# A change to a kernel

A Trainium2 kernel in raw Bass. Each change is traced through the code before it is run; then its result is given, and at the end why.

## The inputs

From the reference program:

~~~python
kernel_name = 'mk_flamingo_gated_d2_seqx_r8_b441f3'
~~~

The reference program's inputs, by name, type and shape:

~~~text
x: float32 [64, 128, 128]
ctx_1024: float32 [64, 77, 128]
mask_Bx1xSxS2_if1: int32 [64, 1, 128, 77]
mask_BxS2_ff1: float32 [64, 77]
g_xattn: float32 [2]
g_ffn: float32 [2]
L0_xattn_Wv: float32 [128, 128]
L0_xattn_Wk: float32 [128, 128]
L0_xattn_Wq: float32 [128, 128]
L0_xattn_Wo: float32 [128, 128]
L0_xattn_bo: float32 [128]
L0_ffn_router_w: float32 [128, 8]
L0_ffn_up_w: float32 [8, 128, 512]
L0_ffn_down_w: float32 [8, 512, 128]
L1_xattn_Wq: float32 [128, 128]
L1_xattn_bq: float32 [128]
L1_xattn_Wk: float32 [128, 128]
L1_xattn_bk: float32 [128]
L1_xattn_Wv: float32 [128, 128]
L1_xattn_bv: float32 [128]
L1_xattn_Wo: float32 [128, 128]
L1_xattn_bo: float32 [128]
L1_ffn_rw1: float32 [128, 512]
L1_ffn_rb1: float32 [512]
L1_ffn_rw2: float32 [512, 8]
L1_ffn_rb2: float32 [8]
L1_ffn_W1: float32 [8, 128, 512]
L1_ffn_b1: float32 [8, 512]
L1_ffn_W2: float32 [8, 512, 128]
L1_ffn_b2: float32 [8, 128]
~~~

## The kernel

This version passes the check below. Parts that the changes do not touch are left out, as marked.

~~~python
from contextlib import ExitStack
import numpy as np
import concourse.bass as bass
from concourse import mybir
F32 = mybir.dt.float32
F16 = mybir.dt.float16
BF16 = mybir.dt.bfloat16
I32 = mybir.dt.int32
ALU = mybir.AluOpType
ACT = mybir.ActivationFunctionType
AX = mybir.AxisListType.X
B, S, D = 64, 128, 128
K2 = 77
H, HD = 16, 8
G = 4
E, HID = 8, 512
C = HID // 128
TB = 4
NBLK = B // TB
TOK = TB * S
TOPK = (4, 2)
CAP = B * S + TOK
TILES = tuple(-(-(k * B * S // TOK + E - 1) // 2) * 2 for k in TOPK)
MAXT = max(TILES)
FREE = 320
INV = 1.0 / np.sqrt(np.float32(HD))
PEN0 = float(-1e20 * INV)
FMIN = float(np.finfo(np.float32).min)
EPS = 1e-5
BQ, BK, BV, BO1, BO0, B2, RB2 = 0, 512, 1024, 1152, 1280, 1408, 1408 + E * D
NBIAS = RB2 + E
C_ID, C_NQ, C_NK, C_SEL, C_UP, C_LOW, C_HALF, C_EPS = 0, 128, 129, 130, 133, 197, 261, 265
C_TRI = C_EPS + TB
C_K = C_TRI + 128
C_J = C_K + TOPK[0] * E
C_TAU = C_J + B * S // TOK
C_ROW0 = C_TAU + MAXT
NCONST = C_ROW0 + E
def wait(eng, sem, value):
    if isinstance(value, int) and value <= 0:
        return
    eng.wait_ge(sem, value)
def loaded(i, p):
    return 8 * (i - p) + 16
def flamingo(nc, x, ctx_in, mask0, mask1, gates_in, consts, wq, wk, wv, wo, biases, small, weights, out, xs, ys):
    with ExitStack() as ctx:
        def sb(name, shape, dt):
            return ctx.enter_context(nc.sbuf_tensor(name, shape, dt))
        def sem(name):
            return ctx.enter_context(nc.semaphore(name))
        made = {}
        def shared_sem(name):
            if name not in made:
                made[name] = sem(name)
            return made[name]
        x_all = sb("x_all", [128, B, D], F32)
# ... lines 57 to 85 left out
        xn = sb("xn", [128, 2, D], F32)
# ... lines 87 to 95 left out
        NP, NPT = H * K2, H * 128
# ... lines 97 to 102 left out
        xn4 = sb("xn4", [128, TB, D], F32)
        hr_hl = sb("hr_hl", [128, 2, C, 128], F16)
# ... lines 105 to 111 left out
        xsc = wide[:, 10 * TOK:11 * TOK].rearrange("p (b d) -> p b d", b=TB)
        bias_f = wide[0:3, 0:3 * NBIAS].rearrange("p (a n) -> p a n", a=3)
        h32 = sb("h32", [128, C, TOK], F32)
# ... lines 115 to 118 left out
        rank = sb("rank", [128, TB, E], F32)
        lmax = sb("lmax", [128, TB], F32)
        lsum = sb("lsum", [128, TB], F32)
        gate = sb("gate", [128, TB, E], F32)
        sel_bf = sb("sel_bf", [128, TB + 1, E], BF16)
        row_end = sb("row_end", [128, E], F32)
        pos = sb("pos", [128, TB, E], F32)
        is_k = sb("is_k", [128, TB, TOPK[0], E], F32)
        pick = sb("pick", [128, TB, TOPK[0], E], F32)
        pick2 = sb("pick2", [128, TB, TOPK[0], E], F32)
        idx_f = sb("idx_f", [128, TB, TOPK[0]], F32)
        idx4 = sb("idx4", [128, TB, TOPK[0]], I32)
        row_all = sb("row_all", [128, B, TOPK[0]], F32)
        idx_all = sb("idx_all", [128, B, TOPK[0]], I32)
        y_off = wide[:, 11 * TOK + 2 * MAXT * E:11 * TOK + 2 * MAXT * E + B * TOPK[0]].rearrange("p (b k) -> p b k", b=B)
        junk = sb("junk", [128, 1], F32)
        spare = sb("spare", [128, 10], F32)
        idx_g = sb("idx_g", [128, 8 // min(TOPK), TOPK[0]], I32)
        gk_all = sb("gk_all", [128, B, TOPK[0]], F32)
        t_cnt = sb("t_cnt", [128, E], F32)
        t_gt = sb("t_gt", [128, E, B * S // TOK], F32)
        t_n = sb("t_n", [128, E], F32)
        t_low = sb("t_low", [1, E, E], F32)
        t_first = sb("t_first", [1, E], F32)
        t_last = sb("t_last", [1, 1], F32)
# ... lines 144 to 150 left out
        ps_s = ctx.enter_context(nc.psum_tensor("ps_s", [128, 4, 512], F32))
        ps_a = ctx.enter_context(nc.psum_tensor("ps_a", [128, 512], F32))
        ps_b = ctx.enter_context(nc.psum_tensor("ps_b", [128, 512], F32))
        ps_6 = ctx.enter_context(nc.psum_tensor("ps_6", [128, 512], F32))
        ps_7 = ctx.enter_context(nc.psum_tensor("ps_7", [128, 512], F32))
        ident = cst[:, C_ID:C_ID + 128]
        def carry_waits(k):
            nc.gpsimd.tensor_tensor(spare[:, k:k + 1], cst[:, C_EPS:C_EPS + 1], cst[:, C_EPS:C_EPS + 1], ALU.add)
# ... lines 159 to 163 left out
        def setup_sp(sp):
            sp.dma_start(cst[:, :], consts).then_inc(m["setup_ld"], 16)
            sp.dma_start(tg[:, :], gates_in.partition_broadcast(128)).then_inc(m["setup_ld"], 16)
            sp.dma_start(wq_s[:, :, :, :], wq).then_inc(m["setup_ld"], 16)
            sp.dma_start(wk_s[:, :, :, :], wk).then_inc(m["setup_ld"], 16)
            sp.dma_start(wv_s[:, :, :], wv).then_inc(m["setup_ld"], 16)
            sp.dma_start(wo_s[:, :, :], wo).then_inc(m["setup_ld"], 16)
            sp.dma_start(bias_f[:, 0, :], biases).then_inc(m["setup_ld"], 16)
            sp.dma_start(pen_f[:, 0, :], mask1).then_inc(m["setup_ld"], 16)
            sp.dma_start(small_w[:, :], small).then_inc(m["setup_ld"], 16)
        NLD = 16 * 9
# ... lines 175 to 180 left out
        def setup_pool(pool):
            nc.gpsimd.memset(v_s[:, :, :, :], 0.0).then_inc(m["setup_chain"], 1)
            nc.gpsimd.memset(ones_all[:, :], 0.0).then_inc(m["setup_chain"], 1)
            nc.gpsimd.memset(pen1[:, :, :], 0.0).then_inc(m["const_ok"], 1)
            nc.gpsimd.memset(full_bf[:, :], 1.0).then_inc(m["const_ok"], 1)
            nc.gpsimd.memset(sel_bf[:, TB, :], 0.0).then_inc(m["const_ok"], 1)
            pool.wait_ge(m["setup_chain"], 2)
            nc.gpsimd.memset(ones_bf[:, :], 1.0).then_inc(m["const_ok"], 1)
            nc.gpsimd.memset(v_s[:, :, :, HD:HD + 1], 1.0).then_inc(m["const_ok"], 1)
            pool.wait_ge(m["setup_ld"], NLD)
            nc.gpsimd.tensor_copy(ident_bf[:, :], ident).then_inc(m["const_ok"], 1)
            nc.gpsimd.tensor_copy(tri_bf[:, :], cst[:, C_TRI:C_TRI + 128]).then_inc(m["const_ok"], 1)
        def setup_act(act):
            act.wait_ge(m["setup_ld"], NLD)
            nc.scalar.activation(tg[:, :], tg[:, :], ACT.Tanh).then_inc(m["const_ok"], 1)
        def parts(dve, v, chain):
            mask = -65536
            for k in range(1, 3):
                chain(nc.vector.tensor_single_scalar(v[:, k].bitcast(I32), v[:, 0].bitcast(I32), mask, op=ALU.bitwise_and))
                chain(nc.vector.tensor_tensor(v[:, 0], v[:, 0], v[:, k], ALU.subtract))
            chain(nc.vector.tensor_copy(v[:, 3], v[:, 0]))
        def setup_dve(dve):
            count = [0]
            chain_sem = m["bias_ok"]
            def chain(ins):
                count[0] += 1
                ins.then_inc(chain_sem, 1)
                dve.wait_ge(chain_sem, count[0])
            dve.wait_ge(m["setup_ld"], NLD)
            nc.vector.tensor_scalar(wq_s[:, :, :, :], wq_s[:, :, :, :], float(INV), None, ALU.mult).then_inc(m["const_ok"], 1)
            v, part, kept = bias_f[:, 0], bias_f[:, 1], bias_f[:, 2]
            sel = cst[0:3, C_SEL:C_SEL + 3]
# ... lines 213 to 228 left out
        BIAS_STEPS = 8 + 2 + 5 + 1 + 6
        NCONST_OK = 9
        def pen_sp(sp):
            sp.wait_ge(m["bias_ok"], BIAS_STEPS)
            sp.wait_ge(m["const_ok"], NCONST_OK)
            for k in range(3):
                sp.dma_start(pen1[k:k + 1, :, :], pen_parts[:, k, :]).then_inc(m["pen_moved"], 16)
        def attention(layer):
            o = layer * B
            n = ("x_ld0", "x_ld1", "ctx_ld0", "ctx_ld1", "mask_ld0", "mask_ld1", "pen", "st1", "st2", "st3", "st4", "xn", "xct", "xct_ev", "q", "q_hi", "q_st",
                 "kv", "v_ev", "k_hi", "k_st", "s", "mx", "sd", "p", "pt0", "pt1", "pt2", "pt3", "pe0", "pe1", "pe2", "pe3",
                 "u", "u_ev", "ut", "rden", "an", "a_t", "at_ev", "o", "x_new")
            s = {k: shared_sem("a_" + k) for k in n}
            neg_q, neg_k = cst[:, C_NQ:C_NQ + 1], cst[:, C_NK:C_NK + 1]
            K = TOPK[layer]
            CHAIN = 13 if layer else 9
            PLACE = 14 if layer else 11
            rn = ("st", "st2", "st3", "st4", "xn", "xt", "hi", "lo", "hid", "h_ev", "h_hi", "h_lo", "l", "lg", "lmax", "sub", "exp",
                  "cmp", "cmq", "cms", "rank", "sel", "prod", "sum", "rec", "gate", "pos", "pos_ev", "end", "is_k", "pick", "idx_f", "idx", "gk", "xsc", "sorted",
                  "idx_g", "combined", "g_ld0", "g_ld1", "w_ld", "w_hi", "w_lo")
            z = {k: shared_sem("r_" + k) for k in rn}
            OR = layer * NBLK
            def xct_of(i):
                return i + 1
            def on(i):
                return not isinstance(i, int) or o <= i < o + B
            def block_on(r):
                return not isinstance(r, int) or OR <= r < OR + NBLK
            def due(r, b, step):
                return b == step % TB and block_on(r - step // TB)
            def sorted_count(R):
                return 16 * TB * (K * (R - OR) + layer * TOPK[0] * NBLK)
            def steps(eng, f):
                for r in (0, 1, 2):
                    for b in range(TB):
                        f(eng, OR + r, b)
                with eng.Fori(OR + 3, OR + NBLK - 1) as r:
                    for b in range(TB):
                        f(eng, r, b)
                for r in (NBLK - 1, NBLK, NBLK + 1, NBLK + 2):
                    for b in range(TB):
                        f(eng, OR + r, b)
            def load(sp, i, p):
                if layer == 0:
                    wait(sp, s["st1"], i - 1)
                    sp.dma_start(x_all[:, bass.ds(i - o, 1), :], x[bass.ds(i - o, 1), :, :].rearrange("b s d -> s b d")).then_inc(s[f"x_ld{p}"], 16)
                wait(sp, s["xct"], xct_of(i - 2))
                sp.dma_start(ctx_s[:, p, :], ctx_in[bass.ds(i - o, 1), :, :].rearrange("b s d -> s (b d)")).then_inc(s[f"ctx_ld{p}"], 16)
                if layer == 0:
                    wait(sp, s["pen"], i - 1)
                    sp.dma_start(mask_s[:, p, :], mask0[bass.ds(i - o, 1), 0, :, :].rearrange("b s k -> s (b k)")).then_inc(s[f"mask_ld{p}"], 16)
            def sp_prog(sp):
                if layer == 0:
                    setup_sp(sp)
                else:
                    sp.wait_ge(m["phase_end"], 2 * 4)
                load(sp, o, 0)
                load(sp, o + 1, 1)
                if layer == 0:
                    pen_sp(sp)
                with sp.Fori(o + 2, o + B - 1, 2) as i:
                    load(sp, i, 0)
                    load(sp, i + 1, 1)
            def pool_batch(pool, i, p):
                if layer == 0:
                    wait(pool, s[f"mask_ld{p}"], loaded(i, p))
                    wait(pool, s["s"], i - 1)
                wait(pool, s["st2"], i + 1)
                nc.gpsimd.tensor_tensor(rstd[:, p, :], mv[:, p, 1:2], cst[:, C_EPS:C_EPS + 1], ALU.add).then_inc(s["st3"], 1)
                if layer == 0:
                    nc.gpsimd.tensor_scalar(pen0[:, p, :], mask_s[:, p, :], 0, PEN0, ALU.is_equal, ALU.mult).then_inc(s["pen"], 1)
                wait(pool, s["st3"], i + 1)
                nc.gpsimd.tensor_tensor(rstd[:, p, :], rstd[:, p, :], cst[:, C_HALF:C_HALF + 1], ALU.pow).then_inc(s["st4"], 1)
            def pool_step(pool, r, b):
                i = r * TB + b
                if b == 2 and block_on(r - 1):
                    R = r - 1
                    pool.wait_ge(z["st2"], R + 1)
                    nc.gpsimd.tensor_tensor(rs4[:, :, 0], mv4[:, :, 1], cst[:, C_EPS:C_EPS + TB], ALU.add).then_inc(z["st3"], 1)
                    pool.wait_ge(z["st3"], R + 1)
                    nc.gpsimd.tensor_tensor(rs4[:, :, 0], rs4[:, :, 0], cst[:, C_HALF:C_HALF + TB], ALU.pow).then_inc(z["st4"], 1)
                if on(i + 2):
                    pool_batch(pool, i + 2, b % 2)
                if layer and on(i + 4):
                    gather(pool, i + 4, b % 2)
                for b_ in range(TB):
                    step = PLACE + (0 if layer else b_)
                    if due(r, b, step):
                        R = r - step // TB
                        if b_ == 0:
                            pool.wait_ge(z["xsc"], R + 1)
                            pool.wait_ge(z["idx"], R + 1)
                            carry_waits(6 + R % 4 if isinstance(R, int) else 1)
                        for k in range(K):
                            nc.gpsimd.indirect_dma_start(xs, bass.IndirectOffsetOnAxis(ap=idx4[:, b_, k:k + 1], axis=0),
                                                         xsc[:, b_, :], None).then_inc(z["sorted"], 16)
            def gather(pool, j, p):
                wait(pool, z["combined"], TOPK[0] * (j - o - 1))
                carry_waits(2)
                nc.gpsimd.tensor_copy(idx_g[:, p:p + 1, :], idx_all[:, bass.ds(j - o, 1), :]).then_inc(z["idx_g"], 1)
                pool.wait_ge(z["idx_g"], j - o + 1)
                carry_waits(3)
                for k in range(TOPK[0]):
                    nc.gpsimd.indirect_dma_start(yg[:, p * TOPK[0] + k, :], None, ys,
                                                 bass.IndirectOffsetOnAxis(ap=idx_g[:, p, k:k + 1], axis=0)).then_inc(z[f"g_ld{p}"], 16)
            def pool_prog(pool):
                if layer == 0:
                    setup_pool(pool)
                else:
                    pool.wait_ge(m["phase_end"], 2 * 4)
                    pool.wait_ge(shared_sem("f_y_st"), 16 * TILES[0])
                    for j in range(4):
                        gather(pool, o + j, j % 2)
                pool_batch(pool, o, 0)
                pool_batch(pool, o + 1, 1)
                steps(pool, pool_step)
                phase_end(pool)
            def next_transposes(pe, i, p):
                pe.wait_ge(s["xn"], i + 1)
                pe.wait_ge(s[f"ctx_ld{p}"], loaded(i, p))
                nc.tensor.transpose(ps_7[:, 0:128], xn[:, p, :], ident)
                return nc.tensor.transpose(ps_7[:, 128:128 + K2], ctx_s[:, p, :], ident[0:K2, 0:K2])
            def prob_transposes(j, sem_):
                ps = (ps_a, ps_b)[j % 2]
                for g in range(G):
                    mm = nc.tensor.transpose(ps[0:K2, g * 128:(g + 1) * 128], p_s[:, j, g, :], ident)
                mm.then_inc(sem_, 1)
            def token_transposes(pe, R):
                pe.wait_ge(z["xn"], R + 1)
                for b in range(TB):
                    mm = nc.tensor.transpose(ps_a[:, b * 128:(b + 1) * 128], xn4[:, b, :], ident)
                mm.then_inc(z["xt"], 1)
            def router_hidden(pe, R, b):
                for c in range(C):
                    for k, (a, w) in enumerate(((0, 0), (1, 0), (0, 1))):
                        mm = nc.tensor.matmul(ps_b[:, c * 128:(c + 1) * 128], rw1_hl[:, w, c * 128:(c + 1) * 128],
                                              xt_hl[:, a, b * 128:(b + 1) * 128], start=k == 0, stop=k == 2)
                mm.then_inc(z["hid"], 1)
# ... lines 367 to 379 left out
            def place(pe, R, i):
                pe.wait_ge(z["sel"], R + 1)
                if on(i + 1):
                    pe.wait_ge(s["xct_ev"], xct_of(i + 1))
                else:
                    pe.wait_ge(s["x_new"], min(i - 2, o + B))
                nc.tensor.matmul(ps_7[:, 0:(TB + 1) * E], tri_bf[:, :], sel_bf[:, :, :].rearrange("p b e -> p (b e)"), start=True, stop=True)
                for b_ in range(TB):
                    mm = nc.tensor.matmul(ps_7[:, (b_ + 1) * E:(TB + 1) * E].rearrange("p (b e) -> p b e", e=E), full_bf[:, :],
                                          sel_bf[:, b_:b_ + 1, :].broadcast_to([128, TB - b_, E]),
                                          start=False, stop=True, skip_group_check=True)
                mm.then_inc(z["pos"], 1)
            def pe_step(pe, r, b):
# ... lines 393 to 465 left out
                for b_ in range(TB):
                    step = 9 + b_ if layer else 8
                    if due(r, b, step):
                        R = r - step // TB
# ... lines 470 to 496 left out
            def pe_prog(pe):
                if layer == 0:
                    pe.wait_ge(m["setup_ld"], NLD)
                    pe.wait_ge(m["const_ok"], NCONST_OK)
                    pe.wait_ge(m["bias_ok"], BIAS_STEPS)
                else:
                    pe.wait_ge(m["pen_moved"], 48)
                    pe.wait_ge(m["phase_end"], 2 * 4)
                next_transposes(pe, o, 0).then_inc(s["xct"], 1)
                steps(pe, pe_step)
                phase_end(pe)
            def evacuate_transposes(act, i, p):
                act.wait_ge(s["xct"], xct_of(i))
                nc.scalar.activation(xc_t[:, p, :], ps_7[:, 0:128 + K2], ACT.Copy).then_inc(s["xct_ev"], 1)
            def router_relu(act, R, b):
                act.wait_ge(z["hid"], R * TB - o + b + 1)
                wait(act, z["h_lo"], R * TB - o + b)
                for c in range(C):
                    ins = nc.scalar.activation(h32[:, c, 0:128], ps_b[:, c * 128:(c + 1) * 128], ACT.Relu, bias=rb1_f[:, c:c + 1])
                ins.then_inc(z["h_ev"], 1)
            def load_weights(act, r):
                act.dma_start(stage[:, :], weights[layer, bass.ds(r - OR, 1), :, :].rearrange("e d n -> d (e n)")).then_inc(z["w_ld"], 16)
            def act_step(act, r, b):
                i = r * TB + b
                if b == 0 and block_on(r):
                    act.wait_ge(z["w_ld"], 16 * (r + 1))
                    nc.scalar.activation(w_hl[:, 0, bass.ds(r - OR, 1), :].rearrange("d e n -> d (e n)"), stage[:, :], ACT.Copy).then_inc(z["w_hi"], 1)
                if b == 2 and block_on(r) and block_on(r + 1):
                    act.wait_ge(z["w_lo"], r + 1)
                    load_weights(act, r + 1)
                p = b % 2
                k, t, w = i - 1, i - 2, i - 3
                def evacuate(j):
                    act.wait_ge(s[f"pt{j}"], t + 1)
                    ps = (ps_a, ps_b)[j % 2]
                    nc.scalar.activation(pt_s[:, j, :, :].rearrange("k g q -> k (g q)"), ps[0:K2, :], ACT.Copy).then_inc(s[f"pe{j}"], 1)
                if due(r, b, 8):
                    act.wait_ge(z["xt"], r - 1)
                    nc.scalar.activation(xt_hl[:, 0, :], ps_a[:, :], ACT.Copy).then_inc(z["hi"], 1)
                if on(i):
                    act.wait_ge(s["q"], i + 1)
                    wait(act, s["q_st"], i)
                    nc.scalar.activation(q_hi[:, :, :].rearrange("p g q -> p (g q)"), ps_6[:, :], ACT.Copy).then_inc(s["q_hi"], 1)
                if on(t):
                    evacuate(0)
                    evacuate(1)
                if on(w):
                    act.wait_ge(s["a_t"], w + 1)
                    nc.scalar.activation(at[:, :], ps_7[:, 0:128], ACT.Copy).then_inc(s["at_ev"], 1)
                if on(t):
                    evacuate(2)
                    evacuate(3)
                if on(i):
                    act.wait_ge(s["kv"], i + 1)
                    nc.scalar.activation(v_s[:, b, :, 0:HD], ps_6[0:K2, G * K2:G * K2 + 128].rearrange("k (h d) -> k h d", h=H),
                                         ACT.Copy).then_inc(s["v_ev"], 1)
                    wait(act, s["k_st"], i)
                    nc.scalar.activation(k_hi[:, :, :].rearrange("p g k -> p (g k)"), ps_6[:, 0:G * K2], ACT.Copy).then_inc(s["k_hi"], 1)
                if on(t):
                    act.wait_ge(s["u"], t + 1)
                    nc.scalar.activation(u_s[:, :, :].rearrange("p g q -> p (g q)"), ps_a[:, :], ACT.Copy).then_inc(s["u_ev"], 1)
                if on(i + 1):
                    evacuate_transposes(act, i + 1, 1 - p)
                if on(k):
                    act.wait_ge(s["sd"], k + 1)
                    nc.scalar.activation(p_s[:, :, :, :].rearrange("q j g k -> q (j g k)"), sd[:, :, :, :].rearrange("q j g k -> q (j g k)"),
                                         ACT.Exp).then_inc(s["p"], 1)
                if layer:
                    for b_ in range(TB):
                        if due(r, b, 8 + b_):
                            router_relu(act, r - (8 + b_) // TB, b_)
                if due(r, b, 11):
                    R = r - 2
                    act.wait_ge(z["xn"], R + 1)
                    wait(act, z["sorted"], sorted_count(R))
                    nc.scalar.activation(xsc[:, :, :], xn4[:, :, :], ACT.Copy).then_inc(z["xsc"], 1)
                if due(r, b, CHAIN):
                    act.wait_ge(z["sub"], r - CHAIN // TB + 1)
                    nc.scalar.activation(lg[:, :, :], lg[:, :, :], ACT.Exp).then_inc(z["exp"], 1)
            def act_prog(act):
                if layer == 0:
                    setup_act(act)
                    act.wait_ge(m["const_ok"], NCONST_OK)
                else:
                    act.wait_ge(m["phase_end"], 2 * 4)
                load_weights(act, OR)
                evacuate_transposes(act, o, 0)
                steps(act, act_step)
                phase_end(act)
            def norm_stats(dve, i, p):
                xb = x_all[:, bass.ds(i - o, 1), :].rearrange("s b d -> s (b d)")
                if layer == 0:
                    wait(dve, s[f"x_ld{p}"], loaded(i, p))
                elif isinstance(i, int):
                    dve.wait_ge(z["combined"], TOPK[0] * (i - o + 1))
                if isinstance(i, int):
                    wait(dve, s["xn"], i - 1)
                nc.vector.bn_stats(stats[:, p, :], xb).then_inc(s["st1"], 1)
            def norm_aggregate(p):
                nc.vector.bn_aggr(mv[:, p, :], stats[:, p, :]).then_inc(s["st2"], 1)
            def normalise(dve, i, p, n):
                wait(dve, s["st1"], n)
                wait(dve, s["st4"], i + 1)
                wait(dve, s["xct"], xct_of(i - 2))
                nc.vector.tensor_scalar(xn[:, p, :], x_all[:, bass.ds(i - o, 1), :].rearrange("s b d -> s (b d)"), mv[:, p, 0:1], rstd[:, p, :],
                                        ALU.subtract, ALU.mult).then_inc(s["xn"], 1)
            def router_logits_out(dve, R):
                dve.wait_ge(z["l"], R * TB + TB)
                nc.vector.tensor_copy(lg[:, :, :].rearrange("p b e -> p (b e)"), ps_s[:, 0, FREE + 128:FREE + 128 + TB * E]).then_inc(z["lg"], 1)
            def router_pick(dve, R):
                dve.wait_ge(z["lg"], R + 1)
                mine = lg[:, :, :].unsqueeze(3).broadcast_to([128, TB, E, E])
                other = lg[:, :, :].unsqueeze(2).broadcast_to([128, TB, E, E])
                nc.vector.tensor_tensor(cmp_a[:, :, :, :], other, mine, ALU.is_gt)
                nc.vector.tensor_tensor(cmp_b[:, :, :, :], other, mine, ALU.is_equal).then_inc(z["cmp"], 1)
                nc.vector.tensor_reduce(lmax[:, :], lg[:, :, :], AX, ALU.max).then_inc(z["lmax"], 1)
                dve.wait_ge(z["lmax"], R + 1)
                nc.vector.tensor_tensor(lg[:, :, :], lg[:, :, :], lmax[:, :].unsqueeze(2).broadcast_to([128, TB, E]), ALU.subtract).then_inc(z["sub"], 1)
                dve.wait_ge(z["cmp"], R + 1)
                low = cst[:, C_LOW:C_LOW + E * E].rearrange("p (a b) -> p a b", a=E).unsqueeze(1).broadcast_to([128, TB, E, E])
                nc.vector.tensor_tensor(cmp_b[:, :, :, :], cmp_b[:, :, :, :], low, ALU.mult).then_inc(z["cmq"], 1)
                dve.wait_ge(z["cmq"], R + 1)
                nc.vector.tensor_tensor(cmp_a[:, :, :, :], cmp_a[:, :, :, :], cmp_b[:, :, :, :], ALU.add).then_inc(z["cms"], 1)
                dve.wait_ge(z["cms"], R + 1)
                nc.vector.tensor_reduce(rank[:, :, :], cmp_a[:, :, :, :], AX, ALU.add).then_inc(z["rank"], 1)
                dve.wait_ge(z["rank"], R + 1)
                nc.vector.tensor_scalar(sel_bf[:, 0:TB, :], rank[:, :, :], float(K), None, ALU.is_lt).then_inc(z["sel"], 1)
            def router_gates(dve, R):
                dve.wait_ge(z["sel"], R + 1)
                dve.wait_ge(z["exp"], R + 1)
                nc.vector.tensor_tensor(lg[:, :, :], lg[:, :, :], sel_bf[:, 0:TB, :], ALU.mult).then_inc(z["prod"], 1)
                dve.wait_ge(z["prod"], R + 1)
                nc.vector.tensor_reduce(lsum[:, :], lg[:, :, :], AX, ALU.add).then_inc(z["sum"], 1)
                dve.wait_ge(z["sum"], R + 1)
                nc.vector.reciprocal(lsum[:, :], lsum[:, :]).then_inc(z["rec"], 1)
                dve.wait_ge(z["rec"], R + 1)
                nc.vector.scalar_tensor_tensor(gate[:, :, :], lg[:, :, :], tg[:, 2 + layer:3 + layer],
                                               lsum[:, :].unsqueeze(2).broadcast_to([128, TB, E]), ALU.mult, ALU.mult).then_inc(z["gate"], 1)
            def token_places(dve, R):
                dve.wait_ge(z["pos"], R + 1)
                dve.wait_ge(z["end"], R)
                nc.vector.tensor_tensor(pos[:, :, :], ps_7[:, 0:TB * E].rearrange("p (b e) -> p b e", b=TB),
                                        row_end[:, :].unsqueeze(1).broadcast_to([128, TB, E]), ALU.add).then_inc(z["pos_ev"], 1)
                dve.wait_ge(z["pos_ev"], R + 1)
                nc.vector.tensor_tensor(row_end[:, :], ps_7[:, TB * E:(TB + 1) * E], row_end[:, :], ALU.add).then_inc(z["end"], 1)
            def token_rows_and_gates(dve, R):
                shape = [128, TB, K, E]
                of_k = is_k[:, :, 0:K, :]
                nc.vector.tensor_tensor(of_k, rank[:, :, :].unsqueeze(2).broadcast_to(shape),
                                        cst[:, C_K:C_K + K * E].rearrange("p (k e) -> p k e", k=K).unsqueeze(1).broadcast_to(shape),
                                        ALU.is_equal).then_inc(z["is_k"], 1)
                dve.wait_ge(z["is_k"], R + 1)
                dve.wait_ge(z["end"], R + 1)
                dve.wait_ge(z["gate"], R + 1)
                nc.vector.tensor_tensor(pick[:, :, 0:K, :], of_k, pos[:, :, :].unsqueeze(2).broadcast_to(shape), ALU.mult)
                nc.vector.tensor_tensor(pick2[:, :, 0:K, :], of_k, gate[:, :, :].unsqueeze(2).broadcast_to(shape), ALU.mult).then_inc(z["pick"], 1)
                dve.wait_ge(z["pick"], R + 1)
                nc.vector.tensor_reduce(idx_f[:, :, 0:K], pick[:, :, 0:K, :], AX, ALU.add).then_inc(z["idx_f"], 1)
                nc.vector.tensor_reduce(gk_all[:, bass.ds((R - OR) * TB, TB), 0:K], pick2[:, :, 0:K, :], AX, ALU.add).then_inc(z["gk"], 1)
                dve.wait_ge(z["idx_f"], R + 1)
                wait(dve, z["sorted"], sorted_count(R))
                nc.vector.tensor_copy(row_all[:, bass.ds((R - OR) * TB, TB), 0:K], idx_f[:, :, 0:K])
                nc.vector.tensor_copy(idx4[:, :, 0:K], idx_f[:, :, 0:K]).then_inc(z["idx"], 1)
            def combine(dve, j, p):
                dve.wait_ge(z[f"g_ld{p}"], 8 * TOPK[0] * (j - o - p) + 16 * TOPK[0])
                xb = x_all[:, bass.ds(j - o, 1), :].rearrange("s b d -> s (b d)")
                for k in range(TOPK[0]):
                    wait(dve, z["combined"], TOPK[0] * (j - o) + k)
                    nc.vector.scalar_tensor_tensor(xb, yg[:, p * TOPK[0] + k, :], gk_all[:, bass.ds(j - o, 1), k:k + 1].rearrange("s b k -> s (b k)"),
                                                   xb, ALU.mult, ALU.add).then_inc(z["combined"], 1)
            def router_split(dve, R, b):
                dve.wait_ge(z["h_ev"], R * TB - o + b + 1)
                wait(dve, z["l"], R * TB + b)
                nc.vector.tensor_copy(hr_hl[:, 0], h32[:, :, 0:128]).then_inc(z["h_hi"], 1)
                dve.wait_ge(z["h_hi"], R * TB - o + b + 1)
                nc.vector.tensor_tensor(hr_hl[:, 1], h32[:, :, 0:128], hr_hl[:, 0], ALU.subtract).then_inc(z["h_lo"], 1)
            def token_rows(R, b):
                return x_all[:, bass.ds((R - OR) * TB + b, 1), :].rearrange("s b d -> s (b d)")
            def dve_step(dve, r, b):
                i = r * TB + b
                p = b % 2
                k, w = i - 1, i - 3
                sc = ps_s[:, :, 0:G * K2].rearrange("q j (g k) -> q j g k", g=G)
                if due(r, b, PLACE):
                    token_places(dve, r - PLACE // TB)
                if on(k):
                    dve.wait_ge(s["s"], k + 1)
# ... lines 684 to 686 left out
                if on(w):
# ... lines 688 to 691 left out
                    nc.vector.tensor_tensor(an[:, :, :], ut[:, :, 0:HD], rden[:, :].unsqueeze(2).broadcast_to([128, H, HD]),
                                            ALU.mult).then_inc(s["an"], 1)
                if due(r, b, 8):
                    dve.wait_ge(z["hi"], r - 1)
                    nc.vector.tensor_tensor(xt_hl[:, 1, :], ps_a[:, :], xt_hl[:, 0, :], ALU.subtract).then_inc(z["lo"], 1)
                if on(i):
                    wait(dve, s["xn"], i + 1)
                    if layer and on(i + 2):
                        dve.wait_ge(z["combined"], TOPK[0] * (i - o + 3))
                    dve.wait_ge(s["q_hi"], i + 1)
                    nc.vector.scalar_tensor_tensor(q_st[:, :, :].rearrange("p g q -> p (g q)"), q_hi[:, :, :].rearrange("p g q -> p (g q)"), neg_q,
                                                   ps_6[:, :], ALU.mult, ALU.add).then_inc(s["q_st"], 1)
                if on(k):
                    dve.wait_ge(s["mx"], k + 1)
# ... lines 706 to 708 left out
                if on(w):
                    dve.wait_ge(s["o"], w + 1)
                    xb = x_all[:, bass.ds(w - o, 1), :].rearrange("s b d -> s (b d)")
                    nc.vector.scalar_tensor_tensor(xb, ps_7[:, 0:128], tg[:, layer:layer + 1], xb, ALU.mult, ALU.add).then_inc(s["x_new"], 1)
                if on(i + 2):
                    norm_stats(dve, i + 2, p)
                if due(r, b, 6):
                    dve.wait_ge(s["x_new"], w + 1)
                if on(i + 1):
                    normalise(dve, i + 1, 1 - p, i + 3 if on(i + 2) else 0)
                if on(i + 2):
                    norm_aggregate(p)
                if due(r, b, 6):
                    for b_ in range(TB):
                        ins = nc.vector.bn_stats(st4[:, b_, :], token_rows(r - 1, b_))
                    ins.then_inc(z["st"], 1)
                if layer:
                    for b_ in range(TB):
                        if due(r, b, 9 + b_):
                            router_split(dve, r - (9 + b_) // TB, b_)
                if on(i):
                    dve.wait_ge(s["k_hi"], i + 1)
                    nc.vector.scalar_tensor_tensor(k_st[:, :, :].rearrange("p g k -> p (g k)"), k_hi[:, :, :].rearrange("p g k -> p (g k)"), neg_k,
                                                   ps_6[:, 0:G * K2], ALU.mult, ALU.add).then_inc(s["k_st"], 1)
                if due(r, b, 6):
                    dve.wait_ge(z["st"], r)
                    nc.vector.memset(junk[:, :], 0.0)
                    for b_ in range(TB):
                        ins = nc.vector.bn_aggr(mv4[:, b_, :], st4[:, b_, :])
                    ins.then_inc(z["st2"], 1)
                if due(r, b, 7):
                    dve.wait_ge(z["st4"], r)
                    wait(dve, z["xsc"], r - 1)
                    for b_ in range(TB):
                        ins = nc.vector.tensor_scalar(xn4[:, b_, :], token_rows(r - 1, b_), mv4[:, b_, 0:1], rs4[:, b_, :], ALU.subtract, ALU.mult)
                    ins.then_inc(z["xn"], 1)
                if b == 1 and block_on(r):
                    dve.wait_ge(z["w_hi"], r + 1)
                    wt = w_hl[:, :, bass.ds(r - OR, 1), :].rearrange("d t e n -> d t (e n)")
                    nc.vector.tensor_tensor(wt[:, 1], stage[:, :], wt[:, 0], ALU.subtract).then_inc(z["w_lo"], 1)
                if layer and on(i + 3):
                    combine(dve, i + 3, 1 - p)
                if due(r, b, CHAIN):
                    router_pick(dve, r - CHAIN // TB)
                    router_gates(dve, r - CHAIN // TB)
                if due(r, b, PLACE):
                    token_rows_and_gates(dve, r - PLACE // TB)
            def dve_prog(dve):
                if layer == 0:
                    setup_dve(dve)
                    dve.wait_ge(m["const_ok"], NCONST_OK)
# ... lines 760 to 778 left out
        def phase_end(eng):
            eng.drain().then_inc(m["phase_end"], 1)
        st4 = sb("st4", [128, TB, 6], F32)
        mv4 = sb("mv4", [128, TB, 2], F32)
        rs4 = sb("rs4", [128, TB, 1], F32)
        def experts(layer):
            o = layer * TILES[0]
            NT = TILES[layer]
# ... lines 787 to 793 left out
            def row_of(eng, u):
                return eng.value_load(tab_row[0:1, bass.ds(u - o, 1)], min_val=0, max_val=E * CAP - TOK)
            def experts_of(eng, u, count):
                return nc.values_load_multi_w_load_instructions(tab_e[0:1, bass.ds(u - o, count)], engines=(eng.engine,), min_val=0, max_val=E - 1)[1]
            def expert_of(eng, u):
                return eng.value_load(tab_e[0:1, bass.ds(u - o, 1)], min_val=0, max_val=E - 1)
            def sp_prog(sp):
# ... lines 801 to 803 left out
                for e in range(E):
                    end = sp.value_load(end_i[0:1, e:e + 1], min_val=0, max_val=E * CAP - TOK)
                    sp.dma_start(xs[bass.ds(end, TOK), :].rearrange("(p j) d -> p (j d)", p=128), zeros).then_inc(s["zeroed"], 16)
                sp.wait_ge(s["zeroed"], 16 * E * (layer + 1))
                sp.wait_ge(shared_sem("r_sorted"), 16 * TB * NBLK * sum(TOPK[0:layer + 1]))
                def load(u, p):
                    wait(sp, s["xt"], u - 1)
                    sp.dma_start(xg[:, p, :], xs[bass.ds(row_of(sp, u), TOK), :].rearrange("(p j) d -> p (j d)", p=128)).then_inc(s[f"xg_ld{p}"], 16)
                def store(u, p):
                    wait(sp, s["y_st"], 16 * u)
                    sp.wait_ge(s["y_ev"], u + 1)
                    sp.dma_start(ys[bass.ds((u - o) * TOK, TOK), :].rearrange("(p j) d -> p (j d)", p=128), y_s[:, p, :]).then_inc(s["y_st"], 16)
                load(o, 0)
                load(o + 1, 1)
# ... lines 818 to 830 left out
                def transposes(u, p):
                    pe.wait_ge(s[f"xg_ld{p}"], loaded(u, p))
                    wait(pe, s["x_lo"], u)
                    for b in range(TB):
                        mm = nc.tensor.transpose(ps_6[:, b * 128:(b + 1) * 128], xg[:, p, b * 128:(b + 1) * 128], ident)
                    mm.then_inc(s["xt"], 1)
                def up_products(u, p, e):
                    pe.wait_ge(s["x_lo"], u + 1)
                    for c in range(C):
                        wait(pe, evs[c], u)
                        for k, (a, w) in enumerate(((0, 0), (1, 0), (0, 1))):
                            mm = nc.tensor.matmul(ps_s[:, c, :], up_hl[:, w, bass.ds(e, 1), c * 128:(c + 1) * 128].rearrange("p e n -> p (e n)"),
                                                  xt2[:, p, a, :], start=k == 0, stop=k == 2)
                        mm.then_inc(ups[c], 1)
# ... lines 845 to 858 left out
                def pair(u):
                    e0, e1, e2 = experts_of(pe, u, 3)
                    up_products(u + 1, 1, e1)
                    transposes(u + 2, 0)
                    down_products(u, 0, e0)
                    up_products(u + 2, 0, e2)
                    transposes(u + 3, 1)
                    down_products(u + 1, 1, e1)
# ... lines 867 to 881 left out
                def tokens_hi(u, p):
                    act.wait_ge(s["xt"], u + 1)
                    wait(act, ups[C - 1], u - 1)
                    nc.scalar.activation(xt2[:, p, 0, :], ps_6[:, :], ACT.Copy).then_inc(s["x_hi"], 1)
                def hidden(u):
                    if layer:
                        e = expert_of(act, u)
                    for c in range(C):
                        act.wait_ge(ups[c], u + 1)
                        wait(act, los[c], u)
                        if layer:
                            nc.scalar.activation(h32[:, c, :], ps_s[:, c, :], ACT.Relu,
                                                 bias=b1_f[:, bass.ds(e, 1), c:c + 1].rearrange("p e c -> p (e c)")).then_inc(evs[c], 1)
                        else:
                            nc.scalar.activation(h32[:, c, :], ps_s[:, c, :], ACT.Gelu_apprx_tanh).then_inc(evs[c], 1)
                def output(u, p):
                    act.wait_ge(s["y"], u + 1)
                    wait(act, s["y_st"], 16 * (u - 1))
                    nc.scalar.activation(y_s[:, p, :], (ps_a, ps_b)[p][:, :], ACT.Copy).then_inc(s["y_ev"], 1)
                def pair(u):
                    hidden(u + 1)
                    tokens_hi(u + 2, 0)
                    output(u, 0)
                    hidden(u + 2)
                    tokens_hi(u + 3, 1)
                    output(u + 1, 1)
# ... lines 908 to 917 left out
            def pool_prog(pool):
                pool.wait_ge(m["phase_end"], base)
                phase_end(pool)
            def tile_table(dve):
                STEPS = 16
                count = [STEPS * layer]
                def chain(ins):
                    count[0] += 1
                    ins.then_inc(s["tab"], 1)
                    dve.wait_ge(s["tab"], count[0])
                row0 = cst[:, C_ROW0:C_ROW0 + E]
                NJ = B * S // TOK
# ... lines 930 to 951 left out
                K = TOPK[layer]
# ... lines 953 to 970 left out
                def tokens_lo(u, p):
                    dve.wait_ge(s["x_hi"], u + 1)
                    nc.vector.tensor_tensor(xt2[:, p, 1, :], ps_6[:, :], xt2[:, p, 0, :], ALU.subtract).then_inc(s["x_lo"], 1)
                def hidden(u, p):
                    for c in range(C):
                        dve.wait_ge(evs[c], u + 1)
                        if c == 0:
                            wait(dve, s["y"], u - 1)
                        nc.vector.tensor_copy(h_hl[:, p, 0, c, :], h32[:, c, :]).then_inc(his[c], 1)
                        dve.wait_ge(his[c], u + 1)
                        nc.vector.tensor_tensor(h_hl[:, p, 1, c, :], h32[:, c, :], h_hl[:, p, 0, c, :], ALU.subtract).then_inc(los[c], 1)
                def pair(u):
                    hidden(u + 1, 1)
                    tokens_lo(u + 2, 0)
                    hidden(u + 2, 0)
                    tokens_lo(u + 3, 1)
# ... lines 987 to 999 left out
        def finish():
            K, NB = TOPK[1], 8 // TOPK[1]
# ... lines 1002 to 1006 left out
                def gather(j, p):
                    wait(pool, summed, K * (j - NB + 1))
                    carry_waits(4)
                    nc.gpsimd.tensor_copy(idx_g[:, p:p + 1, :], idx_all[:, bass.ds(j, 1), :]).then_inc(copied, 1)
                    pool.wait_ge(copied, j + 1)
                    carry_waits(5)
                    for k in range(K):
                        nc.gpsimd.indirect_dma_start(yg[:, p * K + k, :], None, ys,
                                                     bass.IndirectOffsetOnAxis(ap=idx_g[:, p, k:k + 1], axis=0)).then_inc(ld[p], 16)
# ... lines 1016 to 1022 left out
                def combine(j, p):
                    dve.wait_ge(ld[p], (j - p) * (16 * K // NB) + 16 * K)
                    xb = x_all[:, bass.ds(j, 1), :].rearrange("s b d -> s (b d)")
                    for k in range(K):
                        wait(dve, summed, K * j + k)
                        nc.vector.scalar_tensor_tensor(xb, yg[:, p * K + k, :], gk_all[:, bass.ds(j, 1), k:k + 1].rearrange("s b k -> s (b k)"),
                                                       xb, ALU.mult, ALU.add).then_inc(summed, 1)
# ... lines 1030 to 1037 left out
        for layer in range(2):
# ... lines 1039 to 1041 left out
        def store(sp):
            for k in range(8):
                sp.wait_ge(summed, 8 * (k + 1) * per_batch)
                sp.dma_start(out[k * 8:(k + 1) * 8].rearrange("b s d -> s b d"), x_all[:, k * 8:(k + 1) * 8, :]).then_inc(m["out_st"], 16)
            sp.wait_ge(m["out_st"], 128)
        @block.sync
        def _(sp):
            for f in progs["sp"]:
                f(sp)
            store(sp)
        @block.gpsimd
        def _(pool):
            for f in progs["pool"]:
                f(pool)
        @block.scalar
        def _(act):
            for f in progs["act"]:
                f(act)
        @block.vector
        def _(dve):
            for f in progs["dve"]:
                f(dve)
        @block.tensor
        def _(pe):
            for f in progs["pe"]:
                f(pe)
def kernel(**inputs):
# ... lines 1069 to 1073 left out
    def stack(w, rows):
        w = w.reshape((G, 4, 1, HD) + w.shape[1:])
        full = np.zeros((G, 4, 4, HD) + w.shape[4:], w.dtype)
        full[:, :, 0:3] = w
        return full.reshape((G * 128,) + w.shape[4:])
    def stacks(name):
        both = [stack(a[f"L{l}_xattn_{name}"], G).T.reshape(D, G, 128) for l in range(2)]
        return np.ascontiguousarray(np.stack(both, 1))
    def both_t(name):
        return np.ascontiguousarray(np.stack([a[f"L{l}_xattn_{name}"].T for l in range(2)], 1))
    bias = np.concatenate([
        stack(a["L1_xattn_bq"], 0), stack(a["L1_xattn_bk"], 0), a["L1_xattn_bv"], a["L1_xattn_bo"], a["L0_xattn_bo"],
        a["L1_ffn_b2"].reshape(-1), a["L1_ffn_rb2"]])
# ... lines 1087 to 1115 left out
    t = {k: nc.dram_tensor(f"in_{k}", v.shape, mybir.dt.from_np(v.dtype), kind="ExternalInput").ap() for k, v in arrays.items()}
    out = nc.dram_tensor("out_0", (B, S, D), mybir.dt.float32, kind="ExternalOutput").ap()
    xs, ys = (nc.dram_tensor(n, (rows, D), mybir.dt.float32, kind="Internal").ap()
# ... lines 1119 to 1124 left out
~~~

## The check

Each version is built for the chip and then run in the instruction-level simulator with its race detector on. The run must end, and the outputs must be finite and agree with the reference within bounds. A version can fail by a data race, a semaphore race, a deadlock, NaN or inf, wrong values, a read of memory that it has not written, or a refusal by the build. The simulator fills memory that was never written with NaN and refuses most reads of bytes that still belong to an earlier tile.

## Change 1, to the kernel above

~~~diff
--- before.py
+++ after.py
@@ -131,6 +131,8 @@
         row_all = sb("row_all", [128, B, TOPK[0]], F32)
         idx_all = sb("idx_all", [128, B, TOPK[0]], I32)
         y_off = wide[:, 11 * TOK + 2 * MAXT * E:11 * TOK + 2 * MAXT * E + B * TOPK[0]].rearrange("p (b k) -> p b k", b=B)
+        stat_all = sb("stat_all", [128, B, 2], F32)
+        xc4 = sb("xc4", [128, TB, D], F32)
         junk = sb("junk", [128, 1], F32)
         spare = sb("spare", [128, 10], F32)
         idx_g = sb("idx_g", [128, 8 // min(TOPK), TOPK[0]], I32)
@@ -242,9 +244,10 @@
             neg_q, neg_k = cst[:, C_NQ:C_NQ + 1], cst[:, C_NK:C_NK + 1]
             K = TOPK[layer]
             CHAIN = 13 if layer else 9
+            SORT = 13 if layer else 10
             PLACE = 14 if layer else 11
             rn = ("st", "st2", "st3", "st4", "xn", "xt", "hi", "lo", "hid", "h_ev", "h_hi", "h_lo", "l", "lg", "lmax", "sub", "exp",
-                  "cmp", "cmq", "cms", "rank", "sel", "prod", "sum", "rec", "gate", "pos", "pos_ev", "end", "is_k", "pick", "idx_f", "idx", "gk", "xsc", "sorted",
+                  "cmp", "cmq", "cms", "rank", "sel", "prod", "sum", "rec", "gate", "pos", "pos_ev", "end", "is_k", "pick", "idx_f", "idx", "gk", "xsc", "stat", "centred", "sorted",
                   "idx_g", "combined", "g_ld0", "g_ld1", "w_ld", "w_hi", "w_lo")
             z = {k: shared_sem("r_" + k) for k in rn}
             OR = layer * NBLK
@@ -258,6 +261,8 @@
                 return b == step % TB and block_on(r - step // TB)
             def sorted_count(R):
                 return 16 * TB * (K * (R - OR) + layer * TOPK[0] * NBLK)
+            def token_rows(R, b):
+                return x_all[:, bass.ds((R - OR) * TB + b, 1), :].rearrange("s b d -> s (b d)")
             def steps(eng, f):
                 for r in (0, 1, 2):
                     for b in range(TB):
@@ -511,11 +516,26 @@
             def router_relu(act, R, b):
                 act.wait_ge(z["hid"], R * TB - o + b + 1)
                 wait(act, z["h_lo"], R * TB - o + b)
+                wait(act, z["l"], R * TB + b)
                 for c in range(C):
                     ins = nc.scalar.activation(h32[:, c, 0:128], ps_b[:, c * 128:(c + 1) * 128], ACT.Relu, bias=rb1_f[:, c:c + 1])
                 ins.then_inc(z["h_ev"], 1)
+                act.wait_ge(z["h_ev"], R * TB - o + b + 1)
+                nc.scalar.activation(hr_hl[:, 0], h32[:, :, 0:128], ACT.Copy).then_inc(z["h_hi"], 1)
             def load_weights(act, r):
                 act.dma_start(stage[:, :], weights[layer, bass.ds(r - OR, 1), :, :].rearrange("e d n -> d (e n)")).then_inc(z["w_ld"], 16)
+            def normalise_again(act, R):
+                act.wait_ge(z["stat"], R + 1)
+                wait(act, z["sorted"], sorted_count(R))
+                for b_ in range(TB):
+                    ins = nc.scalar.activation(xc4[:, b_, :], token_rows(R, b_), ACT.Identity,
+                                               bias=stat_all[:, bass.ds((R - OR) * TB + b_, 1), 0:1].rearrange("p b k -> p (b k)"))
+                ins.then_inc(z["centred"], 1)
+                act.wait_ge(z["centred"], R + 1)
+                for b_ in range(TB):
+                    ins = nc.scalar.activation(xsc[:, b_, :], xc4[:, b_, :], ACT.Copy,
+                                               scale=stat_all[:, bass.ds((R - OR) * TB + b_, 1), 1:2].rearrange("p b k -> p (b k)"))
+                ins.then_inc(z["xsc"], 1)
             def act_step(act, r, b):
                 i = r * TB + b
                 if b == 0 and block_on(r):
@@ -546,6 +566,8 @@
                 if on(t):
                     evacuate(2)
                     evacuate(3)
+                if due(r, b, SORT):
+                    normalise_again(act, r - SORT // TB)
                 if on(i):
                     act.wait_ge(s["kv"], i + 1)
                     nc.scalar.activation(v_s[:, b, :, 0:HD], ps_6[0:K2, G * K2:G * K2 + 128].rearrange("k (h d) -> k h d", h=H),
@@ -565,11 +587,6 @@
                     for b_ in range(TB):
                         if due(r, b, 8 + b_):
                             router_relu(act, r - (8 + b_) // TB, b_)
-                if due(r, b, 11):
-                    R = r - 2
-                    act.wait_ge(z["xn"], R + 1)
-                    wait(act, z["sorted"], sorted_count(R))
-                    nc.scalar.activation(xsc[:, :, :], xn4[:, :, :], ACT.Copy).then_inc(z["xsc"], 1)
                 if due(r, b, CHAIN):
                     act.wait_ge(z["sub"], r - CHAIN // TB + 1)
                     nc.scalar.activation(lg[:, :, :], lg[:, :, :], ACT.Exp).then_inc(z["exp"], 1)
@@ -657,21 +674,17 @@
                 wait(dve, z["sorted"], sorted_count(R))
                 nc.vector.tensor_copy(row_all[:, bass.ds((R - OR) * TB, TB), 0:K], idx_f[:, :, 0:K])
                 nc.vector.tensor_copy(idx4[:, :, 0:K], idx_f[:, :, 0:K]).then_inc(z["idx"], 1)
-            def combine(dve, j, p):
-                dve.wait_ge(z[f"g_ld{p}"], 8 * TOPK[0] * (j - o - p) + 16 * TOPK[0])
+            def combine(dve, j, p, ks=range(TOPK[0])):
                 xb = x_all[:, bass.ds(j - o, 1), :].rearrange("s b d -> s (b d)")
-                for k in range(TOPK[0]):
+                for k in ks:
+                    if k == 0:
+                        dve.wait_ge(z[f"g_ld{p}"], 8 * TOPK[0] * (j - o - p) + 16 * TOPK[0])
                     wait(dve, z["combined"], TOPK[0] * (j - o) + k)
                     nc.vector.scalar_tensor_tensor(xb, yg[:, p * TOPK[0] + k, :], gk_all[:, bass.ds(j - o, 1), k:k + 1].rearrange("s b k -> s (b k)"),
                                                    xb, ALU.mult, ALU.add).then_inc(z["combined"], 1)
             def router_split(dve, R, b):
-                dve.wait_ge(z["h_ev"], R * TB - o + b + 1)
-                wait(dve, z["l"], R * TB + b)
-                nc.vector.tensor_copy(hr_hl[:, 0], h32[:, :, 0:128]).then_inc(z["h_hi"], 1)
                 dve.wait_ge(z["h_hi"], R * TB - o + b + 1)
                 nc.vector.tensor_tensor(hr_hl[:, 1], h32[:, :, 0:128], hr_hl[:, 0], ALU.subtract).then_inc(z["h_lo"], 1)
-            def token_rows(R, b):
-                return x_all[:, bass.ds((R - OR) * TB + b, 1), :].rearrange("s b d -> s (b d)")
             def dve_step(dve, r, b):
                 i = r * TB + b
                 p = b % 2
@@ -722,10 +735,14 @@
                     for b_ in range(TB):
                         ins = nc.vector.bn_stats(st4[:, b_, :], token_rows(r - 1, b_))
                     ins.then_inc(z["st"], 1)
+                if layer and on(i + 3):
+                    combine(dve, i + 3, 1 - p, (0,))
                 if layer:
                     for b_ in range(TB):
                         if due(r, b, 9 + b_):
                             router_split(dve, r - (9 + b_) // TB, b_)
+                if layer and on(i + 3):
+                    combine(dve, i + 3, 1 - p, (1,))
                 if on(i):
                     dve.wait_ge(s["k_hi"], i + 1)
                     nc.vector.scalar_tensor_tensor(k_st[:, :, :].rearrange("p g k -> p (g k)"), k_hi[:, :, :].rearrange("p g k -> p (g k)"), neg_k,
@@ -738,16 +755,19 @@
                     ins.then_inc(z["st2"], 1)
                 if due(r, b, 7):
                     dve.wait_ge(z["st4"], r)
-                    wait(dve, z["xsc"], r - 1)
+                    wait(dve, z["xt"], r - 1)
                     for b_ in range(TB):
                         ins = nc.vector.tensor_scalar(xn4[:, b_, :], token_rows(r - 1, b_), mv4[:, b_, 0:1], rs4[:, b_, :], ALU.subtract, ALU.mult)
                     ins.then_inc(z["xn"], 1)
+                    of_block = stat_all[:, bass.ds((r - 1 - OR) * TB, TB), :]
+                    nc.vector.tensor_scalar(of_block[:, :, 0:1], mv4[:, :, 0:1], -1.0, None, ALU.mult)
+                    nc.vector.tensor_copy(of_block[:, :, 1:2], rs4[:, :, :]).then_inc(z["stat"], 1)
                 if b == 1 and block_on(r):
                     dve.wait_ge(z["w_hi"], r + 1)
                     wt = w_hl[:, :, bass.ds(r - OR, 1), :].rearrange("d t e n -> d t (e n)")
                     nc.vector.tensor_tensor(wt[:, 1], stage[:, :], wt[:, 0], ALU.subtract).then_inc(z["w_lo"], 1)
                 if layer and on(i + 3):
-                    combine(dve, i + 3, 1 - p)
+                    combine(dve, i + 3, 1 - p, (2, 3))
                 if due(r, b, CHAIN):
                     router_pick(dve, r - CHAIN // TB)
                     router_gates(dve, r - CHAIN // TB)
~~~

### Trace

1. The hunks in order.
   - `stat_all` (128 x 64 x 2 F32, 512 B a partition) and `xc4` (4 x 128 F32, 2048 B a partition) are added.
   - `SORT` = 10 in layer 0, 13 in layer 1; semaphores `r_stat` and `r_centred` are added; `token_rows` moves up.
   - `router_relu` (ACT) takes over the `hr_hl[:, 0]` copy and `h_hi`, and waits on `l` and `h_ev`.
   - `normalise_again` (ACT) reads `x_all` and `stat_all`, writes `xc4`, then `xsc`, and increments `xsc`.
   - `act_step` calls it after `evacuate(3)` and before the `kv`/`k_hi` part; the old step 11 copy from `xn4` goes.
   - `combine` takes `ks`; layer 1 calls it in three pieces.
   - `router_split` loses its first half.
   - Step 7 on DVE waits on `xt` instead of `xsc`, and writes `stat_all`.

2. Space: 2560 B a partition is added. The total cannot be formed because several allocations are left out.

3. `stat_all`: who writes it before ACT reads it? At step 7 DVE writes slot 0 by `tensor_scalar` and slot 1 by `tensor_copy(...).then_inc(z["stat"], 1)`. The Trainium skill states that the Vector queue is strict FIFO, and both writes precede the read on that count. ACT waits `z["stat"]` to `R + 1`. For R = 0, `stat` is 1 after r = 1, b = 3; the reader runs at r = 2, b = 2. The inputs are covered: `rs4` by `dve.wait_ge(z["st4"], r)`, and `mv4` by the same wait, since Pool reads `mv4` only after `st2`.

4. `x_all` read by ACT: are the rows of block R still changing? The last layer write is `x_new`, and step 6 does `dve.wait_ge(s["x_new"], w + 1)` before `bn_stats`. At r = 1, b = 2, w = 3, so all four rows of block 0 are complete. `stat` comes later on DVE. The next writer of those rows is a `combine` of a later phase, behind ACT's `phase_end` drain.

5. `xn4` reuse: the removed wait was `z["xsc"], r - 1`; the new one is `z["xt"], r - 1`. The old ACT reader of `xn4` is gone, and the printed reader left is `token_transposes`, which increments `xt` on its last transpose. For r = 2 (block 1) the value is 1, block 0's transposes. This closes on `mm.then_inc(z["xt"], 1)`.

6. `xc4`: the second group of activations reads what the first wrote, after `act.wait_ge(z["centred"], R + 1)`. The next block's first group overwrites it after the second group, on the same FIFO engine, and waits separate them. The `[128,1]` bias and scale operands are forms ACTIVATE accepts, as the Trainium skill says.

7. `xsc` reuse and the moved wait. `normalise_again` does `wait(act, z["sorted"], sorted_count(R))`. In layer 0, `sorted_count(R)` = 16 * 4 * 4 * R = 256 R: every scatter of blocks 0 to R-1. The old copy ran at step 11 (b = 3); the new one runs at step 10 (b = 2, R = r - 2). When are those scatters issued? In `pool_step`, `step = PLACE + (0 if layer else b_)` = 11, 12, 13, 14. Step 14 (`b_` = 3) is due at b = 2 with block r - 3 = R - 1. So the last four scatters needed are issued by Pool in the same step (r, 2) in which ACT now waits. Is Pool free to reach them?

8. First trips. At r = 2, b = 2: R = 0, value 0, and `wait` returns without waiting. At r = 3, b = 2: R = 1, value 256. Block 0 gives 64 each at (2,3), (3,0), (3,1) and (3,2). Before the last, `sorted` can be at most 192. ACT therefore stands at (3,2) until Pool reaches `b_` = 3 of (3,2).

9. Pool at (3,2) begins with `if b == 2 and block_on(r - 1)`: R = 2, `pool.wait_ge(z["st2"], R + 1)`, so `st2` >= 3. This stands ahead of the scatter loop in program order. `st2` goes up once per block, by the last `bn_aggr` at DVE step 6. For block 2 that is DVE step (3,2).

10. DVE at (3,2), i = 14. The `bn_aggr` group comes after `if on(i): dve.wait_ge(s["k_hi"], i + 1)`, that is `k_hi` >= 15. `k_hi` comes from ACT's `nc.scalar.activation(k_hi[...]...).then_inc(s["k_hi"], 1)`, once per batch. The 15th belongs to ACT step (3,2).

11. ACT at (3,2): `if due(r, b, SORT): normalise_again(...)` precedes `if on(i): act.wait_ge(s["kv"], i + 1)` and the `k_hi` copy. So the 15th `k_hi` lies behind the wait for `sorted` >= 256. The ring: ACT `sorted` 256 -> Pool scatter of (3,2) -> Pool `st2` >= 3 -> DVE `bn_aggr` of (3,2) -> DVE `k_hi` >= 15 -> ACT past `normalise_again`.

12. Could another increment open the ring? `sorted` is raised in the printed code only by those scatters; `st2` only by the block `bn_aggr` (the `a_st2` of `norm_aggregate` is a different semaphore); `k_hi` only there. Parts of `pool_step`, `dve_step` and others are listed as left out, but the quoted lines stand in order in what is printed. Before the change the wait sat at (r,3), after ACT's `k_hi` of (r,2), so the ring was open.

13. Middle trip, r = 8: R = 6, `sorted` 1536, last scatter of block 5 at Pool (8,2) behind `st2` >= 8, behind `k_hi` >= 35: the same ring. Layer 1: PLACE = 14 for all `b_`, so block R-1 is scattered at (R+2, 2) while SORT 13 of block R is at (R+3, 1). That is three steps later, and this ring does not form.

14. Layer 1 remainder. `router_relu` waits on `l` for batch R*TB + b, the same value that `router_split` had used. The `hr_hl[:, 0]` copy follows its `h_ev` wait, and `router_split` still waits on `h_hi`. `combine` in pieces keeps k = 0 to 3 in order, each with `wait(dve, z["combined"], ...)`, and k = 0 carries the `g_ld` wait. `router_logits` is left out.

15. Weighing: steps 3 to 6 leave no unordered access on the way to r = 3. The riskiest new data access, ACT's read of `x_all`, is closed by `stat`. The ring of steps 8 to 11 depends on no schedule; it is met in layer 0 at r = 3, b = 2. The forecast is a deadlock there.

Verdict before the run: it deadlocks (chance of passing: 4 in 100).

### Result

The version deadlocked.

~~~text
DeadlockException: Deadlock detected!
simulate(): machine quiescent with 13 timeline(s) still parked — deadlock:
  Core 0: ACT waits for PL, PL waits for DVE, DVE waits for ACT.
  The program has branches, so an instruction said to be still to come may never run.
  Core 0: ACT is stuck at I-13877 (FusedRegOps, just before kernel.py:531): r_sorted (Sem190) is 192 and must be >= 256. PL I-856 (DMACopy, kernel.py:328) adds 16 on each pass of its loop, and PL is stuck in that loop at I-888; 115 more instructions would add to it.
  Core 0: PL is stuck at I-888 (TensorTensor, kernel.py:312): r_st2 (Sem154) is 2 and must be >= 3. DVE I-4622 (BNStatsAggregat
~~~

## Trying a fix

Step 11 holds: `r_sorted` 192 of 256 is ACT in `normalise_again` at (3,2), `r_st2` 2 of 3 is Pool at (3,2), DVE's part being cut off. `SORT` must exceed 10 in layer 0, so that `k_hi` of (r,2) precedes the wait; 13 in layer 1 is clear.

~~~diff
--- before.py
+++ after.py
@@ -245,5 +245,5 @@
             K = TOPK[layer]
             CHAIN = 13 if layer else 9
-            SORT = 13 if layer else 10
+            SORT = 13 if layer else 11
             PLACE = 14 if layer else 11
             rn = ("st", "st2", "st3", "st4", "xn", "xt", "hi", "lo", "hid", "h_ev", "h_hi", "h_lo", "l", "lg", "lmax", "sub", "exp",
~~~

At (3,3) ACT has issued `k_hi` 15, so DVE can run the block `bn_aggr` and Pool can issue the fourth scatter before ACT needs 256. Pool's wait for `xsc` is also at (r,3), so it is still met there. Counts and space stay. The wait now precedes `kv` and `k_hi` of (r,3), and Pool also needs `a_s` 15, likely given before `a_t`. The earlier `l` wait in layer 1 rests on left-out PE lines. Both look mild. Chance of passing: 82 in 100.

The patched version passed the check.

The run confirms that the ring is gone in layer 0; the patched version was not run on a chip. It cures the fault: the wait for `sorted` stays, and only the layer 0 call moves one batch step later, giving up that earlier start. "`SORT` must exceed 10" is too strong: a call left at step 10 but placed behind the `k_hi` copy would also open this ring (not run; the PE lines are left out). The forecast's order of `a_s` before `a_t` was a guess at left-out lines.

## Why change 1 failed

The rule comes from the code: each engine meets its waits in program order, so a wait must not stand ahead of an increment on which its own fulfilment depends. Before the change the copy sat at step 11, after `k_hi` of the batch before. A chip would hang too: the Trainium skill's hang guide names an unsatisfiable set of semaphore waits as a cause (not run).

The trace in hindsight. The forecast was right: step 7 found that the moved wait needs a scatter issued in the same step, and steps 8 to 11 closed the ring. Step 12 is false on one point: it counts `pool_step` among the functions with parts left out, but `pool_step` is printed whole; the ring does not depend on this. Step 3 is the thinnest: it rests the unsignalled `tensor_scalar` write of `stat_all` on Vector queue order and on the increment of the instruction after it. The patched version keeps those lines and passes the simulator, which settles nothing about the chip there. That pass also shows that the checker finds no fault in the layer 1 changes of step 14, run together with the lines that were left out.

To carry over. When a block is moved earlier in one engine's step together with its waits, list the increments that the engine makes between the new and the old place, and check whether what the moved wait needs depends, through the other engines' program order, on one of them.
